# Depthwise/pointwise plane pipeline: each tile's work re-staggered across the scalar, tensor and vector engines, with separate lags for taps and squares

A Trainium2 kernel in raw Bass, reviewed for correctness before it was run.

## The reference

~~~python
import numpy as np
import jax
import jax.numpy as jnp
def _softmax(x, axis=-1):
    return jax.nn.softmax(x, axis=axis)
def _gelu(x):
    return jax.nn.gelu(x, approximate=True)
def _silu(x):
    return jax.nn.silu(x)
def _sigmoid(x):
    return jax.nn.sigmoid(x)
def _layernorm(x, axis=-1, eps=1e-5):
    m = jnp.mean(x, axis=axis, keepdims=True)
    v = jnp.var(x, axis=axis, keepdims=True)
    return (x - m) / jnp.sqrt(v + eps)
def _scatter_add(tgt, idx, src, axis=0):
    return tgt.at[idx].add(src)
def _segment_sum(src, seg, n):
    return jax.ops.segment_sum(src, seg, n)
kernel_name = 'mk_conv_preact_d2_conv_nchw128_3c73a5'
def setup_inputs(seed: int = 0):
    np.random.seed(seed)
    _w = jnp.asarray
    def _rec_inputs():
        import jax
        import jax.numpy as jnp
        _gk = jax.random.key(seed)
        x = -7.109e-05 + 0.9999 * jax.random.normal(jax.random.fold_in(_gk, 1), (8, 128, 256, 256), jnp.float32)
        return x
    x = _rec_inputs()
    def _L0_conv_setup():
        import jax, jax.numpy as jnp
        import numpy as np
        B, C, H, W, O = (8, 128, 256, 256, 128)
        key = jax.random.key(seed)
        k1, k2, k3, k4 = jax.random.split(key, 4)
        x = jax.random.normal(k1, (B, C, H, W), dtype=jnp.float32)
        theta_s = jax.random.uniform(k2, (C, 2), dtype=jnp.float32, minval=-1.0, maxval=1.0)
        w_dw = jax.random.normal(k3, (C,), dtype=jnp.float32) * 0.1
        w_pw = jax.random.normal(k4, (O, C), dtype=jnp.float32) * (1.0 / np.sqrt(C))
        return {'x': x, 'theta_s': theta_s, 'w_dw': w_dw, 'w_pw': w_pw}
    _L0_conv_all = _L0_conv_setup()
    _L0_conv_in = {k: v for k, v in _L0_conv_all.items() if k in ('theta_s', 'w_dw', 'w_pw', )}
    del _L0_conv_all
    def _L1_conv_setup():
        import jax, jax.numpy as jnp
        import numpy as np
        from jax import lax
        EPS = 1e-05
        def haar_dwt(x):
            B, C, H, W = x.shape
            xr = x.reshape(B, C, H // 2, 2, W // 2, 2)
            x00 = xr[:, :, :, 0, :, 0]
            x01 = xr[:, :, :, 0, :, 1]
            x10 = xr[:, :, :, 1, :, 0]
            x11 = xr[:, :, :, 1, :, 1]
            ll = (x00 + x01 + x10 + x11) * 0.5
            lh = (x00 + x01 - x10 - x11) * 0.5
            hl = (x00 - x01 + x10 - x11) * 0.5
            hh = (x00 - x01 - x10 + x11) * 0.5
            return (ll, lh, hl, hh)
        def haar_idwt(ll, lh, hl, hh):
            y00 = (ll + lh + hl + hh) * 0.5
            y01 = (ll + lh - hl - hh) * 0.5
            y10 = (ll - lh + hl - hh) * 0.5
            y11 = (ll - lh - hl + hh) * 0.5
            B, C, H, W = ll.shape
            top = jnp.stack([y00, y01], axis=-1)
            bot = jnp.stack([y10, y11], axis=-1)
            y = jnp.stack([top, bot], axis=3)
            return y.reshape(B, C, 2 * H, 2 * W)
        def conv1x1(x, w, b):
            return jnp.einsum('bchw,oc->bohw', x, w) + b[None, :, None, None]
        def batchnorm(x, g, b):
            mu = jnp.mean(x, axis=(0, 2, 3), keepdims=True)
            var = jnp.var(x, axis=(0, 2, 3), keepdims=True)
            xh = (x - mu) * lax.rsqrt(var + EPS)
            return xh * g[None, :, None, None] + b[None, :, None, None]
        def layernorm_chw(x, g, b):
            mu = jnp.mean(x, axis=(1, 2, 3), keepdims=True)
            var = jnp.var(x, axis=(1, 2, 3), keepdims=True)
            xh = (x - mu) * lax.rsqrt(var + EPS)
            return xh * g[None, :, None, None] + b[None, :, None, None]
        def dwconv3x3(x, w, b):
            C = x.shape[1]
            y = lax.conv_general_dilated(x, w, (1, 1), [(1, 1), (1, 1)], dimension_numbers=('NCHW', 'OIHW', 'NCHW'), feature_group_count=C)
            return y + b[None, :, None, None]
        gelu = lambda x: jax.nn.gelu(x, approximate=False)
        key = jax.random.key(seed)
        ks = jax.random.split(key, 16)
        C = 128
        B, H, W = (8, 256, 256)
        f = jnp.float32
        s = lambda k, shape, fan: jax.random.normal(k, shape, f) * (1.0 / np.sqrt(fan))
        return {'x': jax.random.normal(ks[0], (B, C, H, W), f), 'w_c1': s(ks[1], (C, 4 * C), 4 * C), 'b_c1': jnp.zeros((C,), f), 'bn1_g': jnp.ones((C,), f), 'bn1_b': jnp.zeros((C,), f), 'dw_w': s(ks[2], (C, 1, 3, 3), 9), 'dw_b': jnp.zeros((C,), f), 'gn_g': jnp.ones((C,), f), 'gn_b': jnp.zeros((C,), f), 'pw1_w': s(ks[3], (C, C), C), 'pw1_b': jnp.zeros((C,), f), 'pw2_w': s(ks[4], (C, C), C), 'pw2_b': jnp.zeros((C,), f), 'w_c2': s(ks[5], (4 * C, C), C), 'b_c2': jnp.zeros((4 * C,), f), 'bn2_g': jnp.ones((4 * C,), f), 'bn2_b': jnp.zeros((4 * C,), f)}
    _L1_conv_all = _L1_conv_setup()
    _L1_conv_in = {k: v for k, v in _L1_conv_all.items() if k in ('w_c1', 'b_c1', 'bn1_g', 'bn1_b', 'dw_w', 'dw_b', 'gn_g', 'gn_b', 'pw1_w', 'pw1_b', 'pw2_w', 'pw2_b', 'w_c2', 'b_c2', 'bn2_g', 'bn2_b', )}
    del _L1_conv_all
    return {
        "x": x,
        "L0_conv_theta_s": _L0_conv_in["theta_s"],
        "L0_conv_w_dw": _L0_conv_in["w_dw"],
        "L0_conv_w_pw": _L0_conv_in["w_pw"],
        "L1_conv_w_c1": _L1_conv_in["w_c1"],
        "L1_conv_b_c1": _L1_conv_in["b_c1"],
        "L1_conv_bn1_g": _L1_conv_in["bn1_g"],
        "L1_conv_bn1_b": _L1_conv_in["bn1_b"],
        "L1_conv_dw_w": _L1_conv_in["dw_w"],
        "L1_conv_dw_b": _L1_conv_in["dw_b"],
        "L1_conv_gn_g": _L1_conv_in["gn_g"],
        "L1_conv_gn_b": _L1_conv_in["gn_b"],
        "L1_conv_pw1_w": _L1_conv_in["pw1_w"],
        "L1_conv_pw1_b": _L1_conv_in["pw1_b"],
        "L1_conv_pw2_w": _L1_conv_in["pw2_w"],
        "L1_conv_pw2_b": _L1_conv_in["pw2_b"],
        "L1_conv_w_c2": _L1_conv_in["w_c2"],
        "L1_conv_b_c2": _L1_conv_in["b_c2"],
        "L1_conv_bn2_g": _L1_conv_in["bn2_g"],
        "L1_conv_bn2_b": _L1_conv_in["bn2_b"],
    }
def reference(x, L0_conv_theta_s, L0_conv_w_dw, L0_conv_w_pw, L1_conv_w_c1, L1_conv_b_c1, L1_conv_bn1_g, L1_conv_bn1_b, L1_conv_dw_w, L1_conv_dw_b, L1_conv_gn_g, L1_conv_gn_b, L1_conv_pw1_w, L1_conv_pw1_b, L1_conv_pw2_w, L1_conv_pw2_b, L1_conv_w_c2, L1_conv_b_c2, L1_conv_bn2_g, L1_conv_bn2_b):
    import jax
    import jax.numpy as jnp
    def _L0_conv_ref(x, theta_s, w_dw, w_pw):
        import jax, jax.numpy as jnp
        import numpy as np
        B, C, H, W, O = (8, 128, 256, 256, 128)
        b, c, h, w = x.shape
        xp = jnp.pad(x, ((0, 0), (0, 0), (1, 1), (1, 1)))
        hp, wp = (h + 2, w + 2)
        t = -theta_s
        ft = jnp.floor(t)
        dt = t - ft
        ft = ft.astype(jnp.int32)
        m = jnp.arange(1, h + 1)
        n = jnp.arange(1, w + 1)
        y0 = jnp.clip(m[None, :] + ft[:, 0:1], 0, hp - 1)
        y1 = jnp.clip(m[None, :] + ft[:, 0:1] + 1, 0, hp - 1)
        x0 = jnp.clip(n[None, :] + ft[:, 1:2], 0, wp - 1)
        x1 = jnp.clip(n[None, :] + ft[:, 1:2] + 1, 0, wp - 1)
        cidx = jnp.arange(c)[:, None, None]
        z1 = xp[:, cidx, y0[:, :, None], x0[:, None, :]]
        z2 = xp[:, cidx, y0[:, :, None], x1[:, None, :]]
        z3 = xp[:, cidx, y1[:, :, None], x0[:, None, :]]
        z4 = xp[:, cidx, y1[:, :, None], x1[:, None, :]]
        dy = dt[:, 0][None, :, None, None]
        dx = dt[:, 1][None, :, None, None]
        s = z1 * (1 - dy) * (1 - dx) + z2 * (1 - dy) * dx + z3 * dy * (1 - dx) + z4 * dy * dx
        s = s * w_dw[None, :, None, None]
        return jnp.einsum('bchw,oc->bohw', s, w_pw)
    def _L1_conv_ref(x, w_c1, b_c1, bn1_g, bn1_b, dw_w, dw_b, gn_g, gn_b, pw1_w, pw1_b, pw2_w, pw2_b, w_c2, b_c2, bn2_g, bn2_b):
        import jax, jax.numpy as jnp
        import numpy as np
        from jax import lax
        EPS = 1e-05
        def haar_dwt(x):
            B, C, H, W = x.shape
            xr = x.reshape(B, C, H // 2, 2, W // 2, 2)
            x00 = xr[:, :, :, 0, :, 0]
            x01 = xr[:, :, :, 0, :, 1]
            x10 = xr[:, :, :, 1, :, 0]
            x11 = xr[:, :, :, 1, :, 1]
            ll = (x00 + x01 + x10 + x11) * 0.5
            lh = (x00 + x01 - x10 - x11) * 0.5
            hl = (x00 - x01 + x10 - x11) * 0.5
            hh = (x00 - x01 - x10 + x11) * 0.5
            return (ll, lh, hl, hh)
        def haar_idwt(ll, lh, hl, hh):
            y00 = (ll + lh + hl + hh) * 0.5
            y01 = (ll + lh - hl - hh) * 0.5
            y10 = (ll - lh + hl - hh) * 0.5
            y11 = (ll - lh - hl + hh) * 0.5
            B, C, H, W = ll.shape
            top = jnp.stack([y00, y01], axis=-1)
            bot = jnp.stack([y10, y11], axis=-1)
            y = jnp.stack([top, bot], axis=3)
            return y.reshape(B, C, 2 * H, 2 * W)
        def conv1x1(x, w, b):
            return jnp.einsum('bchw,oc->bohw', x, w) + b[None, :, None, None]
        def batchnorm(x, g, b):
            mu = jnp.mean(x, axis=(0, 2, 3), keepdims=True)
            var = jnp.var(x, axis=(0, 2, 3), keepdims=True)
            xh = (x - mu) * lax.rsqrt(var + EPS)
            return xh * g[None, :, None, None] + b[None, :, None, None]
        def layernorm_chw(x, g, b):
            mu = jnp.mean(x, axis=(1, 2, 3), keepdims=True)
            var = jnp.var(x, axis=(1, 2, 3), keepdims=True)
            xh = (x - mu) * lax.rsqrt(var + EPS)
            return xh * g[None, :, None, None] + b[None, :, None, None]
        def dwconv3x3(x, w, b):
            C = x.shape[1]
            y = lax.conv_general_dilated(x, w, (1, 1), [(1, 1), (1, 1)], dimension_numbers=('NCHW', 'OIHW', 'NCHW'), feature_group_count=C)
            return y + b[None, :, None, None]
        gelu = lambda x: jax.nn.gelu(x, approximate=False)
        ll, lh, hl, hh = haar_dwt(x)
        h = jnp.concatenate([ll, lh, hl, hh], axis=1)
        h = gelu(batchnorm(conv1x1(h, w_c1, b_c1), bn1_g, bn1_b))
        res = h
        o = dwconv3x3(h, dw_w, dw_b)
        o = layernorm_chw(o, gn_g, gn_b)
        o = conv1x1(o, pw1_w, pw1_b)
        o = gelu(o)
        o = conv1x1(o, pw2_w, pw2_b)
        h = o + res
        h = gelu(batchnorm(conv1x1(h, w_c2, b_c2), bn2_g, bn2_b))
        C = h.shape[1] // 4
        return haar_idwt(h[:, :C], h[:, C:2 * C], h[:, 2 * C:3 * C], h[:, 3 * C:])
    def _gn(v, G=32, eps=1e-5):
        B_, C_, H_, W_ = v.shape
        g = v.reshape(B_, G, C_ // G, H_, W_)
        m = jnp.mean(g, axis=(2, 3, 4), keepdims=True)
        s = jnp.var(g, axis=(2, 3, 4), keepdims=True)
        return ((g - m) / jnp.sqrt(s + eps)).reshape(v.shape)
    def _ln_c(v, eps=1e-6):
        m = jnp.mean(v, axis=1, keepdims=True)
        s = jnp.var(v, axis=1, keepdims=True)
        return (v - m) / jnp.sqrt(s + eps)
    def _ln_t(v, eps=1e-5):
        m = jnp.mean(v, axis=-1, keepdims=True)
        s = jnp.var(v, axis=-1, keepdims=True)
        return (v - m) / jnp.sqrt(s + eps)
    def _to_tokens(v):
        B_, C_, H_, W_ = v.shape
        return v.reshape(B_, C_, H_ * W_).transpose(0, 2, 1)
    def _from_tokens(t, like):
        B_, C_, H_, W_ = like.shape
        return t.transpose(0, 2, 1).reshape(B_, C_, H_, W_)
    x = x + _L0_conv_ref(_gn(x), L0_conv_theta_s, L0_conv_w_dw, L0_conv_w_pw)
    x = x + _L1_conv_ref(_gn(x), L1_conv_w_c1, L1_conv_b_c1, L1_conv_bn1_g, L1_conv_bn1_b, L1_conv_dw_w, L1_conv_dw_b, L1_conv_gn_g, L1_conv_gn_b, L1_conv_pw1_w, L1_conv_pw1_b, L1_conv_pw2_w, L1_conv_pw2_b, L1_conv_w_c2, L1_conv_b_c2, L1_conv_bn2_g, L1_conv_bn2_b)
    return x
_drawn_inputs = setup_inputs
def setup_inputs(seed=0):
    import zlib
    import numpy as np
    out = dict(_drawn_inputs(seed))
    spreads = {'L1_conv_b_c1': (0.0, 0.8),
     'L1_conv_bn1_g': (1.0, 0.2),
     'L1_conv_bn1_b': (0.0, 0.1),
     'L1_conv_dw_b': (0.0, 0.1),
     'L1_conv_gn_g': (1.0, 0.2),
     'L1_conv_gn_b': (0.0, 0.302),
     'L1_conv_pw1_b': (0.0, 0.1),
     'L1_conv_pw2_b': (0.0, 0.8),
     'L1_conv_b_c2': (0.0, 0.8),
     'L1_conv_bn2_g': (1.0, 0.2),
     'L1_conv_bn2_b': (0.0, 0.1)}
    factors = {}
    for name, (base, spread) in spreads.items():
        noise = np.random.default_rng([zlib.crc32(name.encode()), seed]).standard_normal(out[name].shape)
        drawn = base * np.exp(spread * noise) if base else spread * noise
        out[name] = jnp.asarray(drawn.astype(out[name].dtype))
    for name, factor in factors.items():
        out[name] = (out[name] * factor).astype(out[name].dtype)
    return out
~~~

## The kernel before

This version passed the check below.

Parts that the change does not touch are left out, as marked.

~~~python
from contextlib import ExitStack
import concourse.bass as bass
from concourse import mybir
F32 = mybir.dt.float32
BF16 = mybir.dt.bfloat16
ALU = mybir.AluOpType
ACT = mybir.ActivationFunctionType
P = 128
B, H, W = 8, 256, 256
HH, HW = H // 2, W // 2
G = 4
BANK = 512
ROWS = 8
CH = ROWS * W
NCH = H // ROWS
SLOTS = 4
NG = NCH // SLOTS
HC = CH // 4
TROWS = 8
TILE = TROWS * HW
NT = HH // TROWS
PE_TAPS = [(0, 0), (0, 1), (0, 2)]
DVE_TAPS = [(1, 0), (1, 1), (1, 2), (2, 0), (2, 1), (2, 2)]
ADDS = len(DVE_TAPS) - 1
DW_LAG = 2
SQ_LAG = 3
EPS = 1e-5
TINY = 2.0 ** -30
LEAD = 4
assert HC == BANK and NCH % SLOTS == 0 and TILE == 2 * BANK
def preact_kernel(nc, x, theta_s, w_dw, w_pwT, w_c1T, b_c1, bn1_g, bn1_b, dw_w, dw_b, gn_g, gn_b,
                  pw1_wT, pw1_b, pw2_wT, pw2_b, w_c2T, b_c2, bn2_g, bn2_b, out):
    x1_dram = nc.dram_tensor("x1_dram", (B * NCH, P, CH), F32, kind="Internal").ap()
    y1_dram = nc.dram_tensor("y1_dram", (B * NT, P, TILE), F32, kind="Internal").ap()
    h2_dram = nc.dram_tensor("h2_dram", (B * NT, P, TILE), F32, kind="Internal").ap()
    with ExitStack() as ctx:
        def sb(name, shape, dt=F32):
            return ctx.enter_context(nc.sbuf_tensor(name, shape, dt))
        def sem(name):
            return ctx.enter_context(nc.semaphore(name))
        ident = sb("ident", [P, P])
        group_mean = sb("group_mean", [P, P])
        all_mean = sb("all_mean", [P, P])
        ones = sb("ones", [P, W])
        theta = sb("theta", [P, 2])
        wdw = sb("wdw", [P, 1])
        pwT = sb("pwT", [P, P])
        c1T = sb("c1T", [P, 4, P])
        c1H = sb("c1H", [P, 4, P])
        bc1 = sb("bc1", [P, 1])
        bn1 = sb("bn1", [P, 2])
        taps = sb("taps", [P, 9])
        tap_diag = sb("tap_diag", [P, len(PE_TAPS), P])
        bdw = sb("bdw", [P, 1])
        gn = sb("gn", [P, 2])
        pw1T = sb("pw1T", [P, P])
# ... lines 57 to 72 left out
        pad_u = small[:, 12:13]
        q1, bias1, h_scale, h_bias = (small[:, k:k + 1] for k in range(13, 17))
        ln_scale, ln_shift, bias_pw1, h2_mean = (small[:, k:k + 1] for k in range(17, 21))
        z_mean, z_scale, z_bias = small[:, 21:25], small[:, 25:29], small[:, 29:33]
# ... lines 77 to 102 left out
        at[0] = 0
        h_pad = cut((HH + 2) * (HW + 2)).rearrange("p (r c) -> p r c", c=HW + 2)
        o_all = cut(HH * HW).rearrange("p (r c) -> p r c", c=HW)
        y1_in = o_in = [cut(TILE) for _ in range(2)]
        a_buf = [cut(BANK) for _ in range(2)]
        h2_buf = [cut(BANK) for _ in range(2)]
        hT_buf = [cut(4 * (P + 1)).rearrange("p (k c) -> p k c", k=4) for _ in range(2)]
        o_squares = cut(BANK // 2).bitcast(BF16)
        at[0] = (SLOTS * ROWS + 2) * W
        h2_in = [cut(TILE) for _ in range(2)]
        g_buf = [cut(4 * HC).rearrange("p (q n) -> p q n", q=4) for _ in range(2)]
        s_buf = [cut(4 * HC).rearrange("p (n r a c) -> p n r a c", n=2, a=2, c=HW) for _ in range(2)]
        ps = ctx.enter_context(nc.psum_tensor("ps", [P, 8, BANK], F32))
        ps_small = ps[:, 7, :]
# ... lines 117 to 136 left out
        halves_done, out_ready = sem("halves_done"), sem("out_ready")
        y1_loaded = [sem(f"y1_loaded{k}") for k in range(2)]
        h2_loaded = [sem(f"h2_loaded{k}") for k in range(2)]
        xe_loaded = [sem(f"xe_loaded{s}") for s in range(SLOTS)]
        x_counted, x_in_psum, u_done = sem("x_counted"), sem("x_in_psum"), sem("u_done")
        conv_done, x1_ready, sq_done = sem("conv_done"), sem("x1_ready"), sem("sq_done")
        c1_done, y1_ready, y1_counted = sem("c1_done"), sem("y1_ready"), sem("y1_counted")
        h_ready, dw_done, dw_taken, o_squared = sem("h_ready"), sem("dw_done"), sem("dw_taken"), sem("o_squared")
        pw1_done, a_ready, pw2_done, h2_ready = sem("pw1_done"), sem("a_ready"), sem("pw2_done"), sem("h2_ready")
        hT_done, hT_ready = sem("hT_done"), sem("hT_ready")
        gram_done, gram_added = sem("gram_done"), sem("gram_added")
        c2_done, g_ready, s_done = sem("c2_done"), sem("g_ready"), sem("s_done")
        x1_stored = [sem(f"x1_stored{k}") for k in range(2)]
# ... lines 150 to 154 left out
        CONSTS = 7
        def adds(b, j):
            return b * (NT * 2 * ADDS) + j * (2 * ADDS)
        PARAMS = [(theta[:, :], theta_s), (wdw[:, :], w_dw), (pwT[:, :], w_pwT), (c1T[:, :, :], w_c1T),
                  (bc1[:, :], b_c1), (bn1[:, 0:1], bn1_g), (bn1[:, 1:2], bn1_b), (taps[:, :], dw_w),
# ... lines 160 to 168 left out
        def _(sp):
            for dst, src in PARAMS:
                sp.dma_start(dst, src).then_inc(params_in, 16)
            def load_x_ahead(b, g, s):
                sp.wait_ge(x_counted, nth(b * NCH + g * SLOTS + s, SLOTS))
                sp.dma_start(ahead[s], x[b, :, bass.ds((g * SLOTS + s) * CH, CH)]).then_inc(ahead_in[s], 16)
            def load_ring(b, g, s, first=False, last=False):
                t = b * NCH + g * SLOTS + s
                above, below = int(s == 0 and not first), int(s == SLOTS - 1 and not last)
                wait_alone(sp, nth(t, SLOTS), x_in_psum)
                sp.wait_ge(u_done, nth(t, SLOTS if s == SLOTS - 1 else SLOTS - 1))
                sp.dma_start(slot(s, above, below),
                             x[b, :, bass.ds(((g * SLOTS + s) * ROWS - above) * W, (ROWS + above + below) * W)]
                             .rearrange("p (r c) -> p r c", c=W)).then_inc(slot_in[s], 16)
            def load_group(b, g, following, first=False, last=False):
                for s in range(SLOTS):
                    load_ring(b, g, s, first, last)
# ... lines 186 to 191 left out
            def load_image(b, following):
# ... lines 193 to 195 left out
                load_group(b, NG - 1, following, last=True)
                wait_alone(sp, nth((b + 1 + int(following)) * NCH, 1), x_counted)
                with sp.Fori(0, NG) as g:
                    for s in range(SLOTS):
# ... lines 200 to 202 left out
            with sp.Fori(0, NG) as g:
                for s in range(SLOTS):
                    load_x_ahead(0, g, s)
            with sp.Fori(0, B - 1) as b:
                load_image(b, following=True)
            load_image(B - 1, following=False)
            for k in range(2):
                sp.wait_ge(y1_stored[k], 16 * (B * NT // 2) + 16)
            sp.wait_ge(bn1_ready, 1)
            def planes_step(b, i, new, old):
                for k in range(2):
                    j = i * 2 + k
                    if new:
                        sp.wait_ge(h_ready, nth(b * NT + j, 2))
                        sp.dma_start(y1_in[k], y1_dram[b * NT + j]).then_inc(y1_loaded[k], 16)
                    if old:
                        for half in range(2):
                            sp.wait_ge(h2_ready, nth((b - 1) * (2 * NT) + j * 2 + half))
                            sp.dma_start(h2_dram[(b - 1) * NT + j, :, half * BANK:(half + 1) * BANK], h2_buf[half]
                                         ).then_inc(h2_stored[half], 16)
            def planes(b, new=True, old=True):
                with sp.Fori(0, NT // 2) as i:
                    planes_step(b, i, new, old)
            planes(0, old=False)
            with sp.Fori(1, B) as b:
                planes(b)
            planes(B, new=False)
            for k in range(2):
                sp.wait_ge(h2_stored[k], 16 * (B * NT) + 16)
            sp.wait_ge(bn2_ready, 1)
            def load_output_group(g):
                for s in range(SLOTS):
                    if s % 2 == 0:
                        sp.wait_ge(c2_done, nth(g * SLOTS + s, SLOTS - 1))
                        sp.dma_start(h2_in[s // 2], h2_dram[g * 2 + s // 2]).then_inc(h2_loaded[s // 2], 16)
                    if not isinstance(g, int):
                        sp.wait_ge(out_stored[s], g * 16)
                    sp.dma_start(slot(s), x1_dram[g * SLOTS + s].rearrange("p (r c) -> p r c", c=W)
                                 ).then_inc(xe_loaded[s], 16)
            load_output_group(0)
            with sp.Fori(1, B * NG) as g:
                load_output_group(g)
            for s in range(SLOTS):
                sp.wait_ge(out_stored[s], 16 * (B * NG))
        @block.gpsimd
        def _(pool):
# ... lines 249 to 259 left out
            pool.affine_select(out=groups, in_=groups, compare_op=ALU.is_ge, fill=0.0, base=G - 1,
                               pattern=[[G, P // G], [0, G]], channel_multiplier=-1).then_inc(consts_made, 1)
            with pool.Fori(0, B) as b:
                with pool.Fori(0, NG) as g:
                    for s in range(SLOTS):
                        pool.wait_ge(out_ready, b * NCH + g * SLOTS + (s + 1))
                        pool.dma_start(out[b, :, bass.ds((g * SLOTS + s) * CH, CH)]
                                       .rearrange("p (r c) -> p r c", c=W), slot(s)).then_inc(out_stored[s], 16)
        @block.scalar
        def _(act):
            for stored in x1_stored + y1_stored + h2_stored:
                act.sem_inc(stored, 16)
            for counter in (x_in_psum, x1_ready, sq_done, y1_ready, h_ready, a_ready, hT_ready, o_squared, g_ready):
                act.sem_inc(counter, LEAD)
            def square_root(n):
                act.wait_ge(var_ready, n)
                nc.scalar.activation(std, var, ACT.Sqrt).then_inc(std_ready, 1)
            def put_x(b, g, s):
# ... lines 278 to 281 left out
                nc.scalar.activation(banks(k), slot(s).rearrange("p r c -> p (r c)"), ACT.Identity,
                                     bias=bias0).then_inc(x_in_psum, 1)
            def take_x1(b, g, s):
                i = g * SLOTS + s
# ... lines 286 to 290 left out
                nc.scalar.activation(x1_buf[k], banks(k), ACT.Identity,
                                     accum_out=sums_x1[:, 0, bass.ds(i, 1)]).then_inc(x1_ready, 1)
                act.wait_ge(x1_ready, nth(t))
                act.dma_start(x1_dram[t], x1_buf[k]).then_inc(x1_stored[k], 16)
                act.wait_ge(sq_done, nth(t, 1))
                nc.scalar.activation(squares, x1_buf[k], ACT.Square,
                                     accum_out=sums_x1[:, 1, bass.ds(i, 1)]).then_inc(sq_done, 1)
            def shift_group(b, g, first=False):
                for s in range(SLOTS):
                    put_x(b, g, s)
                    if s:
                        take_x1(b, g, s - 1)
                    elif not first:
                        take_x1(b, g - 1, SLOTS - 1)
            def y1_group(b, g):
                for s in range(SLOTS):
                    t = b * NCH + g * SLOTS + s
                    k = s // 2
                    act.wait_ge(c1_done, nth(t))
                    if s % 2 == 0:
                        act.wait_ge(y1_stored[k], b * (16 * NG) + g * 16 + 16)
                        act.wait_ge(y1_counted, nth(t, SLOTS - 1))
                    nc.scalar.activation(y1_out[k][:, (s % 2) * HC:(s % 2 + 1) * HC], ps[:, s, :],
                                         ACT.Identity, bias=bias1).then_inc(y1_ready, 1)
                    if s % 2 == 1:
                        act.wait_ge(y1_ready, nth(t))
                        act.dma_start(y1_dram[b * NT + g * 2 + k], y1_out[k]).then_inc(y1_stored[k], 16)
            with act.Fori(0, B) as b:
                square_root(b * 2 + 1)
                act.wait_ge(primed, b + 2)
                shift_group(b, 0, first=True)
                with act.Fori(1, NG) as g:
                    shift_group(b, g)
                take_x1(b, NG - 1, SLOTS - 1)
                square_root(b * 2 + 2)
                act.wait_ge(c1_ready, b + 1)
                with act.Fori(0, NG) as g:
                    y1_group(b, g)
            square_root(2 * B + 1)
            act.wait_ge(bn1_ready, 1)
            def square_o(b, j):
                for half in range(2):
                    act.wait_ge(dw_acc, adds(b, j) + ((ADDS - 1) * 2 + half + 1))
                    act.wait_ge(o_squared, nth(b * (2 * NT) + j * 2 + half, 1))
                    nc.scalar.activation(o_squares, o_all[:, bass.ds(j * TROWS + 4 * half, 4), :]
                                         .rearrange("p r c -> p (r c)"), ACT.Square,
                                         accum_out=sums_o[:, 1, bass.ds(j * 2 + half, 1)]).then_inc(o_squared, 1)
            def planes_step(b, i, new, old):
                for k in range(2):
                    j = i * 2 + k
                    n = (b - 1) * (2 * NT) + j * 2
                    if old:
                        for half in range(2):
                            act.wait_ge(pw1_done, nth(n + half))
                            act.wait_ge(pw2_done, nth(n + half, 2))
                            nc.scalar.activation(a_buf[half], ps[:, half, :], ACT.Gelu,
                                                 bias=bias_pw1).then_inc(a_ready, 1)
                    if new and not (isinstance(j, int) and j < SQ_LAG):
                        square_o(b, j - SQ_LAG)
                    if old:
                        act.wait_ge(h2_ready, nth(n + 1))
                    if new:
                        act.wait_ge(y1_loaded[k], b * (8 * NT) + i * 16 + 16)
                        nc.scalar.activation(h_pad[:, bass.ds(j * TROWS + 1, TROWS), 1:HW + 1],
                                             y1_in[k].rearrange("p (r c) -> p r c", c=HW), ACT.Gelu,
                                             bias=h_bias, scale=h_scale).then_inc(h_ready, 1)
                    if old:
                        for half in range(2):
                            act.wait_ge(hT_done, nth(n + half))
                            act.wait_ge(gram_done, nth((b - 1) * NT + j, 1))
                            nc.scalar.activation(hT_buf[half][:, :, 0:P],
                                                 ps[:, 4 + half, :].rearrange("p (k c) -> p k c", k=4),
                                                 ACT.Copy).then_inc(hT_ready, 1)
            def warm_gelu(n):
                act.wait_ge(warmed, n)
                nc.scalar.activation(warm[:, :], ones[:, 0:1], ACT.Gelu).then_inc(warmed, 1)
            def planes(b, new=True, old=True):
                warm_gelu(b)
                if old:
                    act.wait_ge(ln_ready, b)
                for i in range(2):
                    planes_step(b, i, new, old)
                with act.Fori(2, NT // 2) as i:
                    planes_step(b, i, new, old)
                if new:
                    for j in range(NT - SQ_LAG, NT):
                        square_o(b, j)
                    square_root(b + (2 * B + 2))
            planes(0, old=False)
            with act.Fori(1, B) as b:
                planes(b)
            planes(B, new=False)
            act.wait_ge(var_ready, 3 * B + 2)
            nc.scalar.activation(z_std[:, :], z_tmp, ACT.Sqrt).then_inc(std_ready, 1)
            warm_gelu(B + 1)
            act.wait_ge(bn2_ready, 1)
            with act.Fori(0, B * NCH // 2) as i:
                for k in range(2):
                    act.wait_ge(c2_done, nth(i * 2 + k))
                    act.wait_ge(s_done, nth(i * 2 + k, 2))
                    for q in range(4):
                        last = nc.scalar.activation(g_buf[k][:, q, :], ps[:, 4 * k + q, :], ACT.Gelu,
                                                    bias=z_bias[:, q:q + 1], scale=z_scale[:, q:q + 1])
                    last.then_inc(g_ready, 1)
        @block.tensor
        def _(pe):
            mm = nc.tensor.matmul
            for counter in (conv_done, c1_done, dw_done, pw1_done, pw2_done, hT_done, gram_done, c2_done):
                pe.sem_inc(counter, LEAD)
            def channel_means(n, weights):
                pe.wait_ge(mom_ready, n)
                mm(ps_small[:, 0:2], weights[:, :], mom, start=True, stop=True).then_inc(gmom_ready, 1)
            def vector_product(n, weights, vec):
                pe.wait_ge(vec_ready, n)
                mm(ps_small[:, 4:5], weights, vec, start=True, stop=True).then_inc(vec_done, 1)
# ... lines 406 to 417 left out
            def c1_group(b, g, last_image):
                for s in range(SLOTS):
                    t = b * NCH + g * SLOTS + s
                    pe.wait_ge(ahead_in[s], b * (32 * NG) + g * 16 + ((16 if last_image else 32) * NG + 16))
                    pe.wait_ge(y1_ready, nth(t, SLOTS))
                    cells = ahead[s].rearrange("p (r a c e) -> p a e r c", a=2, c=HW, e=2)
                    for q in range(4):
                        last = mm(ps[:, s, :], w_c1b[:, q, :], cells[:, q // 2, q % 2, :, :],
# ... lines 426 to 429 left out
            def image(b, last_image=False):
# ... lines 431 to 435 left out
                shift_group(b, 0)
                with pe.Fori(1, NG) as g:
                    shift_group(b, g)
                channel_means(b * 2 + 2, group_mean)
                vector_product(b * 2 + 2, c1T[:, 0, :], q1)
                wait_alone(pe, b + 1, c1_ready)
                with pe.Fori(0, NG) as g:
                    c1_group(b, g, last_image)
            pe.wait_ge(setup_done, 1)
            for bank in range(7):
                last = prime(bank)
            last.then_inc(primed, 1)
            with pe.Fori(0, B - 1) as b:
                image(b)
            image(B - 1, last_image=True)
            def first_conv(b, j, back):
                n = b * (2 * NT) + j * 2
                pe.wait_ge(gram_added, nth(b * NT + j, back))
                for half in range(2):
                    pe.wait_ge(a_ready, nth(n + half, 2))
                    mm(ps[:, half, :], w_pw1b[:, :], o_all[:, bass.ds(j * TROWS + 4 * half, 4), :],
                       start=True, stop=True).then_inc(pw1_done, 1)
            def second_conv(b, j):
                n = b * (2 * NT) + j * 2
                for half in range(2):
                    pe.wait_ge(a_ready, nth(n + half))
                    pe.wait_ge(h2_ready, nth(n + half, 2))
                    mm(ps[:, 2 + half, :], pw2T[:, :], a_buf[half], start=True, stop=True).then_inc(pw2_done, 1)
            def turn_h2(b, j):
                n = b * (2 * NT) + j * 2
                for half in range(2):
                    pe.wait_ge(h2_ready, nth(n + half))
                    pe.wait_ge(hT_ready, nth(n + half, 2))
                    for c in range(4):
                        last = nc.tensor.transpose(ps[:, 4 + half, c * P:(c + 1) * P],
                                                   h2_buf[half][:, c * P:(c + 1) * P], ident[:, :])
                    last.then_inc(hT_done, 1)
            def gram_tile(b, j):
                n = b * (2 * NT) + j * 2
                pe.wait_ge(gram_added, nth(b * NT + j, 1))
                for half in range(2):
                    pe.wait_ge(hT_ready, nth(n + half))
                    for c in range(4):
                        last = mm(ps[:, 0, 0:P + 1], hT_buf[half][:, c, 0:P], hT_buf[half][:, c, :],
                                  start=(half == 0 and c == 0), stop=(half == 1 and c == 3))
                last.then_inc(gram_done, 1)
            def dw_half(b, j, half, last_tile=False):
                pe.wait_ge(h_ready, nth(b * NT + j, 0 if last_tile else -1))
                pe.wait_ge(dw_taken, nth(b * (2 * NT) + j * 2 + half, 2))
                for n, (dy, dx) in enumerate(PE_TAPS):
                    last = mm(ps[:, 6 + half, :], tap_diag[:, n, :],
                              h_pad[:, bass.ds(j * TROWS + (4 * half + dy), 4), dx:dx + HW],
                              start=(n == 0), stop=(n == len(PE_TAPS) - 1))
                last.then_inc(dw_done, 1)
            def planes_step(b, j, new, old):
                early = isinstance(j, int)
                if old:
                    first_conv(b - 1, j, back=1 if early and j == 0 else 2)
                if new and not early:
                    dw_half(b, j - DW_LAG, 0)
                    dw_half(b, j - DW_LAG, 1)
                if old:
                    second_conv(b - 1, j)
                if old and not (early and j == 0):
                    gram_tile(b - 1, j - 1)
                if old:
                    turn_h2(b - 1, j)
            def planes(b, new=True, old=True):
                if old:
                    pe.wait_ge(ln_ready, b)
                for j in range(DW_LAG):
                    planes_step(b, j, new, old)
                with pe.Fori(DW_LAG, NT) as j:
                    planes_step(b, j, new, old)
                if old:
                    gram_tile(b - 1, NT - 1)
                if new:
                    for j in range(NT - DW_LAG, NT):
                        for half in range(2):
                            dw_half(b, j, half, last_tile=(j == NT - 1))
                    channel_means(b + (2 * B + 1), all_mean)
                    vector_product(b + (2 * B + 1), pw1T[:, :], ln_shift)
            pe.wait_ge(bn1_ready, 1)
            planes(0, old=False)
            with pe.Fori(1, B) as b:
                planes(b)
            planes(B, new=False)
            pe.wait_ge(cov_ready, 1)
            mm(ps[0:1, 0, 0:P], h2_mean, ident[:, :], start=True, stop=True).then_inc(cov_done, 1)
            pe.wait_ge(cov_ready, 2)
            mm(ps[:, 1, 0:P], h2_mean_row[:, 0, :], h2_mean_row[:, 1, :], start=True, stop=True).then_inc(cov_done, 1)
            pe.wait_ge(cov_ready, 3)
            mm(ps[:, 2, :], gram[:, 0:P], c2T[:, :, :], start=True, stop=True)
            for q in range(4):
                last = mm(ps[:, 3, q:q + 1], c2T[:, q, :], h2_mean, start=True, stop=True)
            last.then_inc(cov_done, 1)
            pe.wait_ge(cov_ready, 4)
            for q in range(4):
                last = mm(ps[:, 4, q:q + 1], cov_w[:, q, :], ones[:, 0:1], start=True, stop=True)
            last.then_inc(cov_done, 1)
            pe.wait_ge(bn2_ready, 1)
            with pe.Fori(0, B * NG) as g:
                for s in range(SLOTS):
                    k = s % 2
                    if k == 0:
                        pe.wait_ge(h2_loaded[s // 2], g * 16 + 16)
# ... lines 542 to 547 left out
        def _(dve):
            stt, ts, tt = nc.vector.scalar_tensor_tensor, nc.vector.tensor_scalar, nc.vector.tensor_tensor
            for counter in (x_counted, u_done, y1_counted, dw_taken, h2_ready, gram_added, s_done):
                dve.sem_inc(counter, LEAD)
            steps = [0, 0]
# ... lines 553 to 577 left out
            start_steps(0)
            for axis, center, inverse, before, after in ((0, center_y, inv_center_y, up, down),
                                                         (1, center_x, center_w, left, right)):
                th = theta[:, axis:axis + 1]
# ... lines 582 to 585 left out
                done(nc.vector.reciprocal(inverse, center))
                done(ts(before, th, 0.0, None, ALU.max))
                done(tt(before, before, inverse, ALU.mult))
                done(ts(after, tmp, 0.0, None, ALU.max))
                done(tt(after, after, inverse, ALU.mult))
# ... lines 591 to 606 left out
            SETUP_STEPS = 23
            assert steps[1] == SETUP_STEPS
            def count_x(b, g, s, pieces=range(4)):
                seen = g * 16 + 16 if isinstance(b, int) else (b - 1) * (32 * NG) + g * 16 + (16 * NG + 16)
                if 0 in pieces:
                    dve.wait_ge(ahead_in[s], seen)
                for r in pieces:
                    last = nc.vector.bn_stats(stats_x[:, bass.ds((g * SLOTS + s) * 24 + 6 * r, 6)],
                                              ahead[s][:, r * BANK:(r + 1) * BANK])
                if 3 in pieces:
# ... lines 617 to 641 left out
            IMAGE_STEPS = 26
            def image(b, following=True):
# ... lines 644 to 663 left out
                wait_alone(dve, b + 1, shift_ready)
                with dve.Fori(0, NG - 1) as g:
                    shift_group(b, g, following)
                done(pad_row(SLOTS * ROWS + 1))
# ... lines 668 to 676 left out
                stt(out=bias1, in0=ps_small[:, 4:5], scalar=-2.0, in1=bc1[:, :],
                    op0=ALU.mult, op1=ALU.add).then_inc(c1_ready, 1)
                with dve.Fori(0, NG) as g:
                    for s in range(SLOTS):
                        t = b * NCH + g * SLOTS + s
                        dve.wait_ge(y1_ready, nth(t))
                        nc.vector.bn_stats(stats_y1[:, bass.ds(t * 6, 6)],
                                           y1_out[s // 2][:, (s % 2) * HC:(s % 2 + 1) * HC]
                                           ).then_inc(y1_counted, 1)
            with dve.Fori(0, NG) as g:
                for s in range(SLOTS):
                    count_x(0, g, s)
            with dve.Fori(0, B - 1) as b:
                image(b)
            image(B - 1, following=False)
# ... lines 692 to 696 left out
            root(2 * B + 1)
            done(tt(h_scale, bn1[:, 0:1], rstd, ALU.mult))
            done(tt(tmp, mom[:, 0:1], h_scale, ALU.mult))
            tt(h_bias, bn1[:, 1:2], tmp, ALU.subtract)
            for k in range(2):
                dve.wait_ge(y1_stored[k], 16 * (B * NT // 2) + 16)
            for edge in (0, HH + 1):
                nc.vector.memset(h_pad[:, edge, :], 0.0)
            for edge in (0, HW + 1):
                nc.vector.memset(h_pad[:, 1:HH + 1, edge], 0.0)
            for k in range(2):
                last = nc.vector.memset(hT_buf[k][:, :, P], 1.0)
            last.then_inc(bn1_ready, 1)
            dve.wait_ge(bn1_ready, 1)
            MIDDLE = B * IMAGE_STEPS + SETUP_STEPS + steps[1]
            def make_h2(b, j):
                for half in range(2):
                    n = b * (2 * NT) + j * 2 + half
                    dve.wait_ge(pw2_done, nth(n))
                    dve.wait_ge(h2_stored[half], b * (16 * NT) + j * 16 + 16)
                    dve.wait_ge(hT_done, nth(n, 2))
                    stt(out=h2_buf[half].rearrange("p (r c) -> p r c", c=HW),
                        in0=ps[:, 2 + half, :].rearrange("p (r c) -> p r c", c=HW), scalar=bpw2[:, :],
                        in1=h_pad[:, bass.ds(j * TROWS + (4 * half + 1), 4), 1:HW + 1],
                        op0=ALU.add, op1=ALU.add).then_inc(h2_ready, 1)
            def add_taps(b, j, first, end, last_tile=False):
                if first == 0:
                    dve.wait_ge(h_ready, nth(b * NT + j, 0 if last_tile else -1))
                for i in range(first, end):
                    dy, dx = DVE_TAPS[i]
                    w = taps[:, 3 * dy + dx:3 * dy + dx + 1]
                    for half in range(2):
                        n = b * (2 * NT) + j * 2 + half
                        o = o_all[:, bass.ds(j * TROWS + 4 * half, 4), :]
                        h = h_pad[:, bass.ds(j * TROWS + (4 * half + dy), 4), dx:dx + HW]
                        if i == 0:
                            dve.wait_ge(dw_done, nth(n))
                            stt(out=o, in0=h, scalar=w, in1=ps[:, 6 + half, :].rearrange("p (r c) -> p r c", c=HW),
                                op0=ALU.mult, op1=ALU.add).then_inc(dw_taken, 1)
                            continue
                        if i == 1:
                            dve.wait_ge(dw_taken, nth(n))
                        else:
                            dve.wait_ge(dw_acc, adds(b, j) + (2 * (i - 2) + half + 1))
                        total = sums_o[:, 0, bass.ds(j * 2 + half, 1)] if i == ADDS else None
                        stt(out=o, in0=h, scalar=w, in1=o, op0=ALU.mult, op1=ALU.add,
                            accum_out=total).then_inc(dw_acc, 1)
            def add_gram(b, j):
                dve.wait_ge(gram_done, nth(b * NT + j))
                dve.wait_ge(gram_added, nth(b * NT + j, 1))
                tt(gram[:, :], gram[:, :], ps[:, 0, 0:P + 1], ALU.add).then_inc(gram_added, 1)
            def planes_step(b, j, new, old):
                early = isinstance(j, int)
                taps_now = new and not early
                if taps_now:
                    add_taps(b, j - DW_LAG, 0, 2)
                if old:
                    make_h2(b - 1, j)
                if taps_now:
                    add_taps(b, j - DW_LAG, 2, 3)
                if old and not (early and j == 0):
                    add_gram(b - 1, j - 1)
                if taps_now:
                    add_taps(b, j - DW_LAG, 3, ADDS + 1)
            PLANE_STEPS = 15
            def planes(b, new=True, old=True):
                for j in range(DW_LAG):
                    planes_step(b, j, new, old)
                with dve.Fori(DW_LAG, NT) as j:
                    planes_step(b, j, new, old)
                if old:
                    add_gram(b - 1, NT - 1)
                if not new:
                    return
                for j in range(NT - DW_LAG, NT):
                    add_taps(b, j, 0, ADDS + 1, last_tile=(j == NT - 1))
                start_steps(b * PLANE_STEPS + MIDDLE)
                dve.wait_ge(dw_acc, adds(b, NT))
                dve.wait_ge(o_squared, nth(b * (2 * NT), 1 - 2 * NT))
                done(nc.vector.tensor_reduce(mom, sums_o[:, :, :], mybir.AxisListType.X, ALU.add))
                done(ts(mom, mom, 1.0 / (HH * HW), None, ALU.mult))
                done(stt(out=tmp, in0=mom[:, 0:1], scalar=mom[:, 0:1], in1=mom[:, 1:2],
                         op0=ALU.mult, op1=ALU.subtract))
                done(tt(mom[:, 0:1], mom[:, 0:1], bdw[:, :], ALU.add))
                stt(out=mom[:, 1:2], in0=mom[:, 0:1], scalar=mom[:, 0:1], in1=tmp,
                    op0=ALU.mult, op1=ALU.subtract).then_inc(mom_ready, 1)
                normaliser(b + (2 * B + 1), b + (2 * B + 2))
                done(tt(ln_scale, rstd, gn[:, 0:1], ALU.mult))
                done(stt(out=ln_shift, in0=bdw[:, :], scalar=gmom[:, 0:1], in1=ln_scale,
                         op0=ALU.subtract, op1=ALU.mult))
                tt(ln_shift, ln_shift, gn[:, 1:2], ALU.add).then_inc(vec_ready, 1)
                done(ts(w_pw1b[:, :], pw1T[:, :], ln_scale, None, ALU.mult))
                dve.wait_ge(vec_done, b + (2 * B + 1))
                tt(bias_pw1, ps_small[:, 4:5], bpw1[:, :], ALU.add).then_inc(ln_ready, 1)
            planes(0, old=False)
            with dve.Fori(1, B) as b:
                planes(b)
            planes(B, new=False)
            assert steps[1] == PLANE_STEPS
            start_steps(MIDDLE + B * PLANE_STEPS)
            count = float(B * HH * HW)
            dve.wait_ge(gram_added, nth(B * NT, 1))
            ts(h2_mean, gram[:, P:P + 1], 1.0 / count, None, ALU.mult).then_inc(cov_ready, 1)
            dve.wait_ge(cov_done, 1)
            ts(h2_mean_row[:, 0, :], ps[0:1, 0, 0:P], -1.0, None, ALU.mult)
            nc.vector.tensor_copy(h2_mean_row[:, 1, :], ps[0:1, 0, 0:P]).then_inc(cov_ready, 1)
            dve.wait_ge(cov_done, 2)
            stt(out=gram[:, 0:P], in0=gram[:, 0:P], scalar=1.0 / count, in1=ps[:, 1, 0:P],
                op0=ALU.mult, op1=ALU.add).then_inc(cov_ready, 1)
            dve.wait_ge(cov_done, 3)
# ... lines 807 to 818 left out
            tt(z_bias, z_bias, bn2[:, 1, :], ALU.add).then_inc(bn2_ready, 1)
            with dve.Fori(0, B * NG) as g:
                for s in range(SLOTS):
                    t = g * SLOTS + s
                    k = s % 2
                    even, odd = (g_buf[k][:, q::2, :].rearrange("p q (r c) -> p q r c", c=HW) for q in range(2))
                    dve.wait_ge(g_ready, nth(t))
                    tt(s_buf[k][:, :, :, 0, :], even, odd, ALU.add)
# ... lines 827 to 838 left out
def kernel(**inputs):
# ... lines 840 to 871 left out
    for name, a in laid.items():
        a = np.ascontiguousarray(a)
        feed["in_" + name] = a
        args[name] = nc.dram_tensor("in_" + name, a.shape, mybir.dt.from_np(a.dtype), kind="ExternalInput").ap()
    args["out"] = nc.dram_tensor("out_x", (B, P, H * W), F32, kind="ExternalOutput").ap()
# ... lines 877 to 880 left out
~~~

## The change

The plane phase runs image b's depthwise convolution alongside image b-1's two pointwise convolutions and its Gram accumulation. This change re-staggers that phase so each engine meets its inputs later and stalls less. The scalar engine builds h and copies the transposed h2 one tile behind. The tensor engine transposes the previous tile's h2 early and places the Gram product between the two depthwise halves. The vector engine takes its taps three tiles behind and makes h2 at the end of the step, while squares run four tiles behind.

~~~diff
--- before.py
+++ after.py
@@ -22,9 +22,10 @@
 PE_TAPS = [(0, 0), (0, 1), (0, 2)]
 DVE_TAPS = [(1, 0), (1, 1), (1, 2), (2, 0), (2, 1), (2, 2)]
 ADDS = len(DVE_TAPS) - 1
 DW_LAG = 2
-SQ_LAG = 3
+TAP_LAG = 3
+SQ_LAG = 4
 EPS = 1e-5
 TINY = 2.0 ** -30
 LEAD = 4
 assert HC == BANK and NCH % SLOTS == 0 and TILE == 2 * BANK
@@ -334,34 +335,39 @@
                     act.wait_ge(o_squared, nth(b * (2 * NT) + j * 2 + half, 1))
                     nc.scalar.activation(o_squares, o_all[:, bass.ds(j * TROWS + 4 * half, 4), :]
                                          .rearrange("p r c -> p (r c)"), ACT.Square,
                                          accum_out=sums_o[:, 1, bass.ds(j * 2 + half, 1)]).then_inc(o_squared, 1)
+            def make_h(b, j, k, count, old):
+                if old:
+                    act.wait_ge(h2_ready, nth((b - 1) * (2 * NT) + j * 2 + 1))
+                act.wait_ge(y1_loaded[k], count * 16 + b * (8 * NT))
+                nc.scalar.activation(h_pad[:, bass.ds(j * TROWS + 1, TROWS), 1:HW + 1],
+                                     y1_in[k].rearrange("p (r c) -> p r c", c=HW), ACT.Gelu,
+                                     bias=h_bias, scale=h_scale).then_inc(h_ready, 1)
+            def copy_hT(b, j):
+                for half in range(2):
+                    act.wait_ge(hT_done, nth(b * (2 * NT) + j * 2 + half))
+                    act.wait_ge(gram_done, nth(b * NT + j, 1))
+                    nc.scalar.activation(hT_buf[half][:, :, 0:P],
+                                         ps[:, 4 + half, :].rearrange("p (k c) -> p k c", k=4),
+                                         ACT.Copy).then_inc(hT_ready, 1)
             def planes_step(b, i, new, old):
                 for k in range(2):
                     j = i * 2 + k
+                    first = isinstance(j, int) and j == 0
                     n = (b - 1) * (2 * NT) + j * 2
+                    if new and not first:
+                        make_h(b, j - 1, 1 - k, i + k, old)
                     if old:
                         for half in range(2):
                             act.wait_ge(pw1_done, nth(n + half))
                             act.wait_ge(pw2_done, nth(n + half, 2))
                             nc.scalar.activation(a_buf[half], ps[:, half, :], ACT.Gelu,
                                                  bias=bias_pw1).then_inc(a_ready, 1)
+                    if old and not first:
+                        copy_hT(b - 1, j - 1)
                     if new and not (isinstance(j, int) and j < SQ_LAG):
                         square_o(b, j - SQ_LAG)
-                    if old:
-                        act.wait_ge(h2_ready, nth(n + 1))
-                    if new:
-                        act.wait_ge(y1_loaded[k], b * (8 * NT) + i * 16 + 16)
-                        nc.scalar.activation(h_pad[:, bass.ds(j * TROWS + 1, TROWS), 1:HW + 1],
-                                             y1_in[k].rearrange("p (r c) -> p r c", c=HW), ACT.Gelu,
-                                             bias=h_bias, scale=h_scale).then_inc(h_ready, 1)
-                    if old:
-                        for half in range(2):
-                            act.wait_ge(hT_done, nth(n + half))
-                            act.wait_ge(gram_done, nth((b - 1) * NT + j, 1))
-                            nc.scalar.activation(hT_buf[half][:, :, 0:P],
-                                                 ps[:, 4 + half, :].rearrange("p (k c) -> p k c", k=4),
-                                                 ACT.Copy).then_inc(hT_ready, 1)
             def warm_gelu(n):
                 act.wait_ge(warmed, n)
                 nc.scalar.activation(warm[:, :], ones[:, 0:1], ACT.Gelu).then_inc(warmed, 1)
             def planes(b, new=True, old=True):
@@ -371,8 +377,12 @@
                 for i in range(2):
                     planes_step(b, i, new, old)
                 with act.Fori(2, NT // 2) as i:
                     planes_step(b, i, new, old)
+                if new:
+                    make_h(b, NT - 1, 1, NT // 2, old)
+                if old:
+                    copy_hT(b - 1, NT - 1)
                 if new:
                     for j in range(NT - SQ_LAG, NT):
                         square_o(b, j)
                     square_root(b + (2 * B + 2))
@@ -488,27 +498,30 @@
                               start=(n == 0), stop=(n == len(PE_TAPS) - 1))
                 last.then_inc(dw_done, 1)
             def planes_step(b, j, new, old):
                 early = isinstance(j, int)
+                before = old and not (early and j == 0)
                 if old:
                     first_conv(b - 1, j, back=1 if early and j == 0 else 2)
+                if before:
+                    turn_h2(b - 1, j - 1)
                 if new and not early:
                     dw_half(b, j - DW_LAG, 0)
+                if before:
+                    gram_tile(b - 1, j - 1)
+                if new and not early:
                     dw_half(b, j - DW_LAG, 1)
                 if old:
                     second_conv(b - 1, j)
-                if old and not (early and j == 0):
-                    gram_tile(b - 1, j - 1)
-                if old:
-                    turn_h2(b - 1, j)
             def planes(b, new=True, old=True):
                 if old:
                     pe.wait_ge(ln_ready, b)
                 for j in range(DW_LAG):
                     planes_step(b, j, new, old)
                 with pe.Fori(DW_LAG, NT) as j:
                     planes_step(b, j, new, old)
                 if old:
+                    turn_h2(b - 1, NT - 1)
                     gram_tile(b - 1, NT - 1)
                 if new:
                     for j in range(NT - DW_LAG, NT):
                         for half in range(2):
@@ -748,28 +761,26 @@
             def planes_step(b, j, new, old):
                 early = isinstance(j, int)
                 taps_now = new and not early
                 if taps_now:
-                    add_taps(b, j - DW_LAG, 0, 2)
-                if old:
-                    make_h2(b - 1, j)
-                if taps_now:
-                    add_taps(b, j - DW_LAG, 2, 3)
+                    add_taps(b, j - TAP_LAG, 0, ADDS)
                 if old and not (early and j == 0):
                     add_gram(b - 1, j - 1)
                 if taps_now:
-                    add_taps(b, j - DW_LAG, 3, ADDS + 1)
+                    add_taps(b, j - TAP_LAG, ADDS, ADDS + 1)
+                if old:
+                    make_h2(b - 1, j)
             PLANE_STEPS = 15
             def planes(b, new=True, old=True):
-                for j in range(DW_LAG):
+                for j in range(TAP_LAG):
                     planes_step(b, j, new, old)
-                with dve.Fori(DW_LAG, NT) as j:
+                with dve.Fori(TAP_LAG, NT) as j:
                     planes_step(b, j, new, old)
                 if old:
                     add_gram(b - 1, NT - 1)
                 if not new:
                     return
-                for j in range(NT - DW_LAG, NT):
+                for j in range(NT - TAP_LAG, NT):
                     add_taps(b, j, 0, ADDS + 1, last_tile=(j == NT - 1))
                 start_steps(b * PLANE_STEPS + MIDDLE)
                 dve.wait_ge(dw_acc, adds(b, NT))
                 dve.wait_ge(o_squared, nth(b * (2 * NT), 1 - 2 * NT))
~~~

## The check

The check is the build for the chip, then a run in the instruction-level simulator with its race detector on. The run must end, and the outputs must be finite and agree with the reference within bounds. The ways it can end:

A. it passes
B. a data race: two accesses to the same memory (SBUF, PSUM or DRAM) that nothing orders, a PSUM bank conflict among them
C. a semaphore race: a wait that different increments can meet, or an increment or clear that is not ordered with a wait and can change what the wait sees
D. deadlock or hang: instructions wait on each other for ever, whether the build finds the cycle, the simulator stops, or the run times out
E. NaN or inf turns up in an output or on the way
F. wrong values: finite, but they differ from the reference by more than the check allows
G. a read of memory that was never written or still holds another tile's data, or an access out of bounds
H. the build refuses the kernel: no space, an operand or instruction that the hardware rules do not allow, or a check of the builder such as low-precision accumulation
I. the chip stops the program with an error

## The review, before the run

The definition of `nth` is not shown. Its uses fit `nth(n, back) = n + 1 + LEAD - back`, and that form is assumed here. The constants are NT = 16, ADDS = 5, DW_LAG = 2, TAP_LAG = 3 and SQ_LAG = 4.

**PSUM bank 0 (least trust).** `first_conv(j)` and `gram_tile(j-1)` share bank 0.
- Before, the Gram product followed `second_conv(j)`, whose `a_ready` wait proved that the Gelu had read bank 0. It now precedes `second_conv(j)`, so that proof is gone.
- What remains is `pe.wait_ge(hT_ready, nth(n + half))` for tile j-1. ACT issues `copy_hT(b - 1, j - 1)` after both Gelus of tile j, so this increment follows the bank 0 read in ACT order.
- The kernel already trusts completion order on ACT: `last.then_inc(g_ready, 1)` covers four activations.
- `add_gram(j-1)` is finished before `first_conv(j+1)` by `back=2`. Step 0 uses `back=1`, which covers the previous image's last Gram tile. Closed.

**Other banks.**
- Banks 2 and 3: `second_conv(j)` waits for `h2_ready` of tile j-1.
- Banks 4 and 5: `turn_h2(j-1)` waits for `hT_ready` of tile j-2.
- Banks 6 and 7: `dw_half` of tile j-2 waits for `dw_taken` of tile j-3. The DVE now produces that in the same numbered step, as its first work there.
- The Gram group's eight matmuls have no other bank 0 write among them.

**h_pad.**
- `make_h(b, j-1)` overwrites rows that `make_h2(b-1, j-1)` reads as the residual. It waits for `h2_ready` at `j * 2 + 1` with its own j, so both halves are done.
- The old image's taps ended before `ln_ready`.
- `dw_half(j-2)` needs h tile j-1, which ACT makes at the start of step j. Taps for tile j-3 need h tile j-2.

**o_all.** The first tap of tile t overwrites it at DVE step t+3, after `dw_done` of tile t. The PE raises that after `first_conv(t+2)`, so the old read is over.

**Small buffers.**
- `a_buf` is guarded by `pw2_done` of tile j-1.
- `hT_buf` is guarded by `gram_done` of tile j-2.
- `h2_buf` is guarded by `hT_done` and `h2_stored` of tile j-1.

**y1_in parity and counts.**
- For k = 0, tile 2i-1 uses buffer 1 and waits for 16i, which is load i-1.
- For k = 1, tile 2i uses buffer 0 and waits for 16(i+1).
- The tail uses buffer 1 and 16·8 = 128. Each buffer gains 128 per image, matching `b * (8 * NT)`.

**Trip counts.**
- `make_h`: tiles 0–2 early, 3–14 in the loop, 15 in the tail. That is 16, and `copy_hT` matches.
- Taps: tiles 0–12 in the loop, 13–15 in the tail.
- `dw_half`: 0–13, then 14–15.
- Squares: 0–11, then 12–15.
- The tap ranges 0..4 and 5 give ten `dw_acc` increments per tile, as `adds` expects.

**Deadlock.** Steady state, step j:
- PE `first_conv(j)` needs the Gelus and `add_gram` from step j-1.
- ACT `make_h(j-1)` needs `make_h2(j-1)`.
- PE `turn_h2(j-1)` needs the same, plus the copies from step j-1.
- `dw_half(j-2)` needs `make_h(j-1)` and the first tap of tile j-3. That tap needs only `dw_done` and `make_h2(j-1)` from step j-1.
- `gram_tile(j-1)` needs `copy_hT(j-1)`, which needs `turn_h2(j-1)` and the Gelus of j.
- `add_gram(j-1)` follows it, and `make_h2(j)` needs `second_conv(j)`, whose Gelus are already done.
- `square_o(j-4)` needs step j-1's last tap.

No edge points forward. SP loads y1(j) after `h_ready` of j-2 and stores h2(j) after `make_h2(j)`, which adds no cycle. In the tails, `turn_h2(15)`, `copy_hT(15)`, `gram_tile(15)` and `add_gram(15)` run in that order, and `make_h(15)` precedes `dw_half(14)`. The passes with only new or only old work drop edges.

**Removed wait.** The old-only pass no longer has ACT wait on `h2_ready`. Nothing ACT does there touches h_pad, and `copy_hT` has its own `hT_done` wait.

**Same-engine hazards on DVE.** Every tap after the first keeps its `dw_taken` or `dw_acc` wait, and `add_gram` keeps its `gram_added` wait.

**Build and numerics.** Runtime offsets with negative constants and an integer plus a loop expression were already used (`j - DW_LAG`, `adds(0, j)`). No tensor is added. Arithmetic and accumulation order are the same.

Chances: A 0.91, B 0.03, C 0.01, D 0.02, E 0.003, F 0.01, G 0.003, H 0.012, I 0.002.

Forecast: A

## The result

The version passed the check.

## Which parts matter

Each of these was run through the same check:

- the change without its part at lines 348 to 375 (from `if new and not (isinstance(j, int) and j < SQ_LAG):`) of the kernel before: failed with a data race ("RaceCondition: Single-core race (core 0) / WRITE(arena) without proper synchronization with prior op WRITE(arena) which is Activation instruction #1427, but this WRITE is only synchronized with Activation instructions through #1425. / Prior Instruction I-1322 : ACT Activation wait:S[y1_loaded0]>=16 out=[dt.float32@arena_set+131:[[38700, 128], [130, 8], [1, 128]]] in=[dt.float32@arena_set+33284:[[38700, 128], [1, 1024]], dt.float32@small_set+16:[[40, 128], [1, 1]], dt.float32@small_set+15:[[40, 128], [1, 1]], 0] func=ActivationFunctionType.Gelu  update:S[")

## Why

**h_pad, one writer per tile.** `make_h` runs one tile late. In `planes_step` it covers tiles 0 to 2 in the unrolled steps and 3 to 14 in the loop, and the tail call `make_h(b, NT - 1, 1, NT // 2, old)` covers tile 15. The run with a part left out bears on this count.

- The part at lines 348 to 375 deletes the old inline Gelu and the old inline copies of the transposed h2, and adds the tail calls. Without it, the inline Gelu stays beside the new `make_h`, so tiles 0 to 14 are written twice.
- The reported prior write fits tile 0 of h_pad. Offset 131 is row 1, column 1 of rows of 130. Input offset 33284 is 16900 + 16384, the start of `y1_in[0]`. `small` 15 and 16 are `h_scale` and `h_bias`.
- In `planes(0)` the inline Gelu for tile 0 and `make_h(b, 0, 0, 1, old)` both wait for `y1_loaded[0]` at 16, and neither waits for `h_ready`.
- The tool does not print the second instruction, so naming it as the second Gelu is an inference. If so, the race detector did not take program order on the scalar engine as ordering the two writes.

**Residual against the new h.** `make_h2(b-1, j-1)` reads the h_pad rows that `make_h(b, j-1)` overwrites. `act.wait_ge(h2_ready, nth((b - 1) * (2 * NT) + j * 2 + 1))` uses the helper's own j, so it covers both halves. Dropping that wait would leave the overwrite unordered with the read (not run).

**PSUM bank 0.** `gram_tile(j-1)` now runs between `first_conv(j)` and `second_conv(j)`, so the `a_ready` wait of `second_conv` no longer protects the Gelu's read.

- Its replacement is `pe.wait_ge(hT_ready, nth(n + half))`. The scalar engine issues `copy_hT(b - 1, j - 1)` after both Gelus of tile j.
- Placing `copy_hT` before those Gelus would let the Gram product overwrite bank 0 too early (not run).
- The return direction holds because `first_conv` waits for `gram_added` with `back=2`, or `back=1` at tile 0.

**y1_in counts.** `make_h(b, j - 1, 1 - k, i + k, old)` waits for 16·i on buffer 1 when k = 0, and for 16·(i+1) on buffer 0 when k = 1.

- With i + 1 for k = 0, the scalar engine would wait for load i of buffer 1. SP issues that load only after `h_ready` of tile 2i-1, which comes from this same Gelu, so both would hang (not run).
- With i for k = 1, the Gelu could read before its load landed (not run).

**Lags.** At the tensor engine's loop step j, from j = 3, `dw_half(j-2)` needs `dw_taken` of tile j-3. The vector engine produces that first in its own step j, from `dw_done` of the step before. The squares are skipped for j < 4, which is exactly what the two unrolled passes of `planes_step` cover. A lag of 5 would call `square_o(b, -1)` on the first loop trip (not run).

**What the evidence does not settle.** The definition of `nth` is not printed; n + 1 + LEAD - back fits every printed use. No run isolates the bank 0 move, the tap lag or the square lag. Their explanations rest on the code and on the full version passing.

## On a chip

No chip run is shown, and neither is any timing, so whether the new stagger stalls less is open. The Trainium skill's PSUM page says two engines in one bank and quadrant at once raise an error rather than stall, so on a chip the bank 0 ordering through `hT_ready` has to hold under real timing.

## The review in hindsight

The forecast was right. The deciding step was bank 0: the review saw that the `a_ready` proof was gone and found its replacement in "this increment follows the bank 0 read in ACT order". The count "`make_h`: tiles 0–2 early, 3–14 in the loop, 15 in the tail" is the one the failing run bears on, since keeping the old Gelu breaks it.

There is one real gap. The "Same-engine hazards" paragraph covers only the vector engine, although this change also moves scalar-engine writes. The failing run probably shows two unordered writes on the scalar engine itself. Saying that each h_pad tile has exactly one scalar writer per image, and that `make_h` has no `h_ready` wait to order a second, would have settled h_pad within an image from the printed lines.

The deadlock list also says the first tap "needs only `dw_done` and `make_h2(j-1)`". It omits the tap's `h_ready` wait on tile j-2, though the h_pad section mentions that need and the conclusion stands.

## What to carry to other kernels

When work moves into a helper that runs a step later, count the writers of each tile over prologue, loop and tail. The run above that kept the old copy beside the new one ended in a data race between two writes. When a reorder removes a wait that was protecting a PSUM bank, name the wait that now does so: the Trainium skill's PSUM page says two engines meeting in one bank and quadrant are not arbitrated.
